# Layer-0 attention: the per-block target score and running-bound operands on the scalar and vector engines

A Trainium2 kernel in raw Bass, reviewed for correctness before it was run.

## The reference

~~~python
import numpy as np
import jax
import jax.numpy as jnp
def _softmax(x, axis=-1):
    return jax.nn.softmax(x, axis=axis)
def _gelu(x):
    return jax.nn.gelu(x, approximate=True)
def _silu(x):
    return jax.nn.silu(x)
def _sigmoid(x):
    return jax.nn.sigmoid(x)
def _layernorm(x, axis=-1, eps=1e-05):
    m = jnp.mean(x, axis=axis, keepdims=True)
    v = jnp.var(x, axis=axis, keepdims=True)
    return (x - m) / jnp.sqrt(v + eps)
def _scatter_add(tgt, idx, src, axis=0):
    return tgt.at[idx].add(src)
def _segment_sum(src, seg, n):
    return jax.ops.segment_sum(src, seg, n)
kernel_name = 'mk_gnn_preln_d4_gnn_r8_df7e54'
def setup_inputs(seed: int=0):
    np.random.seed(seed)
    _w = jnp.asarray
    def _rec_inputs():
        import jax
        import jax.numpy as jnp
        _gk = jax.random.key(seed)
        x = -0.000202 + 1 * jax.random.normal(jax.random.fold_in(_gk, 1), (12500, 64), jnp.float32)
        src = jax.random.randint(jax.random.fold_in(_gk, 2), (400000,), 0, 12500, jnp.int32)
        dst = jax.random.randint(jax.random.fold_in(_gk, 3), (400000,), 0, 12500, jnp.int32)
        _o = jnp.argsort(dst, stable=True)
        src = src[_o]
        dst = dst[_o]
        edge_attr_64 = -8.16379e-05 + 0.999858 * jax.random.normal(jax.random.fold_in(_gk, 12), (400000, 64), jnp.float32)
        edge_weight = jax.random.uniform(jax.random.fold_in(_gk, 14), (400000,), jnp.float32, 0.0, 1)
        edge_weight_n2 = jax.random.uniform(jax.random.fold_in(_gk, 15), (400000,), jnp.float32, 0.0, 1)
        return (x, src, dst, edge_attr_64, edge_weight, edge_weight_n2)
    x, src, dst, edge_attr_64, edge_weight, edge_weight_n2 = _rec_inputs()
    def _L0_gnn_setup():
        import jax, jax.numpy as jnp
        import numpy as np
        N = 12500
        E = 200000
        H = 64
        key = jax.random.key(seed)
        k1, k2, k3, k4, k5 = jax.random.split(key, 5)
        x = jax.random.normal(k1, (N, H), dtype=jnp.float32)
        src = jax.random.randint(k2, (E,), 0, N, dtype=jnp.int32)
        off = jax.random.randint(k3, (E,), 1, N, dtype=jnp.int32)
        dst = (src + off) % N
        edge_index = jnp.stack([src, dst])
        w_i = jax.random.normal(k4, (H,), dtype=jnp.float32) / np.sqrt(H)
        w_j = jax.random.normal(k5, (H,), dtype=jnp.float32) / np.sqrt(H)
        return {'x': x, 'edge_index': edge_index, 'w_i': w_i, 'w_j': w_j}
    _L0_gnn_all = _L0_gnn_setup()
    _L0_gnn_in = {k: v for k, v in _L0_gnn_all.items() if k in ('w_i', 'w_j')}
    del _L0_gnn_all
    def _L1_gnn_setup():
        import jax, jax.numpy as jnp
        import numpy as np
        N_NODES = 12500
        N_EDGES = 200000
        D_FEAT = 64
        key = jax.random.key(seed)
        k1, k2 = jax.random.split(key)
        x = jax.random.normal(k1, (N_NODES, D_FEAT), dtype=jnp.float32)
        edge_index = jax.random.randint(k2, (2, N_EDGES), 0, N_NODES, dtype=jnp.int64)
        return {'x': x, 'edge_index': edge_index}
    _L1_gnn_all = _L1_gnn_setup()
    _L1_gnn_in = {k: v for k, v in _L1_gnn_all.items() if k in ()}
    del _L1_gnn_all
    def _L2_gnn_setup():
        import jax, jax.numpy as jnp
        import numpy as np
        NUM_NODES = 12500
        EMBED_DIM = 64
        NUM_EDGES = 156250
        NUM_LAYERS = 3
        key = jax.random.key(seed)
        k1, k2 = jax.random.split(key)
        edge_index = jax.random.randint(k1, (2, NUM_EDGES), 0, NUM_NODES, dtype=jnp.int32)
        emb = 0.1 * jax.random.normal(k2, (NUM_NODES, EMBED_DIM), dtype=jnp.float32)
        return {'edge_index': edge_index, 'emb': emb}
    _L2_gnn_all = _L2_gnn_setup()
    _L2_gnn_in = {k: v for k, v in _L2_gnn_all.items() if k in ()}
    del _L2_gnn_all
    def _L3_gnn_setup():
        import jax, jax.numpy as jnp
        import numpy as np
        N_NODES = 12500
        N_PAIRS = 200000
        F = 64
        H = 4
        D = F // H
        key = jax.random.key(seed)
        ks = jax.random.split(key, 9)
        x = jax.random.normal(ks[0], (N_NODES, F), dtype=jnp.float32)
        w_ij = jax.random.normal(ks[1], (N_PAIRS, F), dtype=jnp.float32)
        phi_r_cut = jax.random.uniform(ks[2], (N_PAIRS,), dtype=jnp.float32)
        pair_mask = jnp.ones((N_PAIRS,), dtype=jnp.float32)
        Wq = jax.random.normal(ks[3], (H, D, D), dtype=jnp.float32) / np.sqrt(D)
        Wk = jax.random.normal(ks[4], (H, D, D), dtype=jnp.float32) / np.sqrt(D)
        Wv = jax.random.normal(ks[5], (H, D, D), dtype=jnp.float32) / np.sqrt(D)
        idx_i = jnp.sort(jax.random.randint(ks[6], (N_PAIRS,), 0, N_NODES)).astype(jnp.int64)
        idx_j = jax.random.randint(ks[7], (N_PAIRS,), 0, N_NODES).astype(jnp.int64)
        return {'x': x, 'w_ij': w_ij, 'phi_r_cut': phi_r_cut, 'pair_mask': pair_mask, 'Wq': Wq, 'Wk': Wk, 'Wv': Wv, 'idx_i': idx_i, 'idx_j': idx_j}
    _L3_gnn_all = _L3_gnn_setup()
    _L3_gnn_in = {k: v for k, v in _L3_gnn_all.items() if k in ('Wq', 'Wk', 'Wv')}
    del _L3_gnn_all
    return {'x': x, 'src': src, 'dst': dst, 'edge_attr_64': edge_attr_64, 'edge_weight': edge_weight, 'edge_weight_n2': edge_weight_n2, 'L0_gnn_w_i': _L0_gnn_in['w_i'], 'L0_gnn_w_j': _L0_gnn_in['w_j'], 'L3_gnn_Wq': _L3_gnn_in['Wq'], 'L3_gnn_Wk': _L3_gnn_in['Wk'], 'L3_gnn_Wv': _L3_gnn_in['Wv']}
def reference(x, src, dst, edge_attr_64, edge_weight, edge_weight_n2, L0_gnn_w_i, L0_gnn_w_j, L3_gnn_Wq, L3_gnn_Wk, L3_gnn_Wv):
    import jax
    import jax.numpy as jnp
    def _L0_gnn_ref(x, edge_index, w_i, w_j):
        import jax, jax.numpy as jnp
        import numpy as np
        N = 12500
        E = 200000
        H = 64
        n = x.shape[0]
        loops = jnp.arange(n, dtype=edge_index.dtype)
        src = jnp.concatenate([edge_index[0], loops])
        dst = jnp.concatenate([edge_index[1], loops])
        s_i = x @ w_i
        s_j = x @ w_j
        e = jax.nn.leaky_relu(s_i[dst] + s_j[src], 0.01)
        e_max = jax.ops.segment_max(e, dst, num_segments=n)
        e_exp = jnp.exp(e - e_max[dst])
        denom = jax.ops.segment_sum(e_exp, dst, num_segments=n)
        alpha = e_exp / denom[dst]
        out = jax.ops.segment_sum(alpha[:, None] * x[src], dst, num_segments=n)
        return jax.nn.relu(out)
    def _L1_gnn_ref(x, edge_index):
        import jax, jax.numpy as jnp
        import numpy as np
        N_NODES = 12500
        N_EDGES = 200000
        D_FEAT = 64
        N = x.shape[0]
        row, col = (edge_index[0], edge_index[1])
        w = jnp.where(row != col, jnp.ones((), x.dtype), jnp.zeros((), x.dtype))
        loop = jnp.arange(N, dtype=row.dtype)
        row_a = jnp.concatenate([row, loop])
        col_a = jnp.concatenate([col, loop])
        w_a = jnp.concatenate([w, jnp.ones((N,), x.dtype)])
        deg = jax.ops.segment_sum(w_a, row_a, num_segments=N)
        dinv = jnp.where(deg > 0, jax.lax.rsqrt(deg), jnp.zeros((), x.dtype))
        norm = dinv[row_a] * w_a * dinv[col_a]
        out = jax.ops.segment_sum(norm[:, None] * x[col_a], row_a, num_segments=N)
        return out
    def _L2_gnn_ref(edge_index, emb):
        import jax, jax.numpy as jnp
        import numpy as np
        NUM_NODES = 12500
        EMBED_DIM = 64
        NUM_EDGES = 156250
        NUM_LAYERS = 3
        n = emb.shape[0]
        row, col = (edge_index[0], edge_index[1])
        deg = jax.ops.segment_sum(jnp.ones((row.shape[0],), emb.dtype), col, num_segments=n)
        deg_inv_sqrt = jnp.where(deg > 0, jax.lax.rsqrt(jnp.maximum(deg, 1.0)), 0.0).astype(emb.dtype)
        norm = deg_inv_sqrt[row] * deg_inv_sqrt[col]
        x = emb
        acc = emb
        for _ in range(NUM_LAYERS):
            msgs = norm[:, None] * x[row]
            x = jax.ops.segment_sum(msgs, col, num_segments=n)
            acc = acc + x
        return acc / (NUM_LAYERS + 1)
    def _L3_gnn_ref(x, w_ij, phi_r_cut, pair_mask, Wq, Wk, Wv, idx_i, idx_j):
        import jax, jax.numpy as jnp
        import numpy as np
        N_NODES = 12500
        N_PAIRS = 200000
        F = 64
        H = 4
        D = F // H
        n, f = x.shape
        h, d, _ = Wq.shape
        xh = x.reshape(n, h, d)
        wh = w_ij.reshape(-1, h, d)
        q_i = jnp.einsum('nhd,hde->nhe', xh, Wq)[idx_i]
        k_j = jnp.einsum('nhd,hde->nhe', xh, Wk)[idx_j]
        alpha = (q_i * wh * k_j).sum(axis=-1) / jnp.sqrt(jnp.asarray(d, x.dtype))
        alpha = alpha * (pair_mask * phi_r_cut)[:, None]
        v_j = jnp.einsum('nhd,hde->nhe', xh, Wv)[idx_j]
        out = jax.ops.segment_sum(alpha[..., None] * v_j, idx_i, num_segments=n)
        return out.reshape(n, f)
    edge_index = jnp.stack([src, dst])
    h = jnp.maximum(_layernorm(x, axis=-1), 0.0)
    x = x + _L0_gnn_ref(h, edge_index, L0_gnn_w_i, L0_gnn_w_j)
    h = jnp.maximum(_layernorm(x, axis=-1), 0.0)
    x = x + _L1_gnn_ref(h, edge_index)
    h = jnp.maximum(_layernorm(x, axis=-1), 0.0)
    x = x + _L2_gnn_ref(edge_index, h)
    h = jnp.maximum(_layernorm(x, axis=-1), 0.0)
    x = x + _L3_gnn_ref(h, edge_attr_64, edge_weight, edge_weight_n2, L3_gnn_Wq, L3_gnn_Wk, L3_gnn_Wv, src, dst)
    return x
_drawn_inputs = setup_inputs
def setup_inputs(seed=0):
    import zlib
    import numpy as np
    out = dict(_drawn_inputs(seed))
    spreads = {}
    factors = {}
    for name, (base, spread) in spreads.items():
        noise = np.random.default_rng([zlib.crc32(name.encode()), seed]).standard_normal(out[name].shape)
        drawn = base * np.exp(spread * noise) if base else spread * noise
        out[name] = jnp.asarray(drawn.astype(out[name].dtype))
    for name, factor in factors.items():
        out[name] = (out[name] * factor).astype(out[name].dtype)
    return out
~~~

## The kernel before

This version passed the check below.

Parts that the change does not touch are left out, as marked.

~~~python
from contextlib import ExitStack
import concourse.bass as bass
from concourse import mybir
ALU = mybir.AluOpType
ACT = mybir.ActivationFunctionType
F32 = mybir.dt.float32
BF16 = mybir.dt.bfloat16
I32 = mybir.dt.int32
AX = mybir.AxisListType
P = 128
HUGE = 1.0e30
def gnn_four_layers(nc, x, src, dst, edge_attr, edge_weight, edge_weight2, w_i, w_j, Wq, Wk, Wv, out):
    N, F = x.shape
    E = src.shape[0]
    HEADS, D, _ = Wq.shape
    EPS = 1e-5
    NBLK = -(-N // P)
    REST = N - (NBLK - 1) * P
    ROWS = NBLK * P
    JT = 2
    GROUP = JT * P
    PT, PG = 8, 4
    NPART = 4
    most = E // GROUP + NBLK
    ITERS = -(-most // (NPART * PG))
    NG = ITERS * NPART * PG
    SLOTS = NG * GROUP
    RA = F + 4
    A_LO, A_LON, A_PHI, A_IDX = F, F + 1, F + 2, F + 3
    RB = 2
    T = E // P
    SC = 5
    CHUNKS = 5
    TURNS = T // (SC * CHUNKS)
    LOW = 8
    HIGH = -(-NBLK // LOW)
    CT = 25
    CTURNS = T // (CT * CHUNKS)
    assert CTURNS * CT * CHUNKS == T and HIGH <= 32
    assert T * P == E and TURNS * SC * CHUNKS == T and D * HEADS == F
    fileA = nc.dram_tensor("fileA", (SLOTS, RA), F32, kind="Internal").ap()
    fileB = nc.dram_tensor("fileB", (SLOTS + E + GROUP, RB), F32, kind="Internal").ap()
    blkfile = nc.dram_tensor("blkfile", (3, NG), I32, kind="Internal").ap()
    TABW = [F + 2, F, F, F, F, 2 * F]
    table = [nc.dram_tensor(f"table{l}", (ROWS, w), F32, kind="Internal").ap() for l, w in enumerate(TABW)]
    with ExitStack() as ctx:
        def sb(name, shape, dt=F32):
            return ctx.enter_context(nc.sbuf_tensor(name, shape, dt))
        def sem(name):
            return ctx.enter_context(nc.semaphore(name))
# ... lines 51 to 58 left out
        ones_b = sb("ones_b", [P, P], BF16)
        blkrow = sb("blkrow", [1, 2, NG], I32)
        blk_i = sb("blk_i", [P, 3, NG // P], I32)
        next_i = sb("next_i", [P, 1], I32)
# ... lines 63 to 82 left out
        BIG = NBLK * F
# ... lines 84 to 88 left out
        q_sb = area[:, 4 * BIG:5 * BIG].rearrange("p (b f) -> p b f", f=F)
        acc1 = area[:, 2 * BIG:2 * BIG + NBLK * (F + 1)].rearrange("p (b f) -> p b f", f=F + 1)
        hs = area[:, 3 * BIG + NBLK:3 * BIG + NBLK + NBLK * (F + 2)].rearrange("p (b f) -> p b f", f=F + 2)
        node0 = area[:, 5 * BIG - NG:5 * BIG]
        rowrow = area[0:1, 5 * BIG - 2 * NG:5 * BIG - NG].bitcast(I32)
        cut = [0]
        def carve(n):
            a = area[:, cut[0]:cut[0] + n]
            cut[0] += n
            return a
        srcI = carve(T).bitcast(I32)
        dstI = carve(T).bitcast(I32)
        phi = carve(T)
        TB = T + 1
        keys = carve(2 * TB // 2 + 1).bitcast(BF16)[:, 0:2 * TB].rearrange("p (k t) -> p k t", k=2)
        los = carve(3 * TB // 2 + 1).bitcast(BF16)[:, 0:3 * TB].rearrange("p (k t) -> p k t", k=3)
        lowkeys = carve(2 * TB // 2 + 1).bitcast(BF16)[:, 0:2 * TB].rearrange("p (k t) -> p k t", k=2)
        FILL = NG * JT // 64
        fillA = carve(FILL * RA).rearrange("p (r c) -> p r c", c=RA)
        fillB = carve(FILL * RB).rearrange("p (r c) -> p r c", c=RB)
        ends = carve(2 * T)
        phi2 = ends[:, 0:T]
        work_i = ends[:, T:2 * T].bitcast(I32)
        ends = ends.rearrange("p (t c) -> p t c", c=RB)
        assert cut[0] <= 5 * BIG and FILL * 64 == NG * JT
        PIECE = PT * P
        ring = sb("ring", [P, CHUNKS * SC * P + CHUNKS * SC * NBLK])
        ohlo = ring[:, 0:CHUNKS * SC * P].bitcast(BF16).rearrange("p (c t k n) -> p c t k n", c=CHUNKS, t=SC, k=2)
        ohkey = ring[:, CHUNKS * SC * P:CHUNKS * SC * (P + NBLK)].bitcast(BF16).rearrange(
            "p (c t k b) -> p c t k b", c=CHUNKS, t=SC, k=2)
        pos = sb("pos", [P, CHUNKS, SC, 2])
        posI = sb("posI", [P, CHUNKS, SC, 2], I32)
        trash = sb("trash", [P, 2, NBLK])
        BATCHES = [(0, 1), (2, 3, 4)]
        NB = len(BATCHES)
        assert sum(map(len, BATCHES)) == SC
        rowB = sb("rowB", [P, CHUNKS, SC, RB])
        rec_area = sb("rec_area", [P, NPART * PT * RA])
        rowA = rec_area[:, 0:CHUNKS * SC * RA].rearrange("p (c t w) -> p c t w", c=CHUNKS, t=SC)
        CW = 64 + 2 * LOW
        ohcount = ring[:, 0:CHUNKS * CT * CW // 2].bitcast(BF16).rearrange("p (c t w) -> p c t w", c=CHUNKS, t=CT)
        rec = rec_area[:, :].rearrange("p (q t w) -> p q t w", q=NPART, t=PT)
        recB = sb("recB", [P, NPART, PT, RB])
        gat = sb("gat", [P, NPART, PT, 2 * F])
        highkeys = gat[:, :, :, :].rearrange("p q t w -> p (q t w)")[:, 0:TB].bitcast(BF16).rearrange("p (k t) -> p k t", k=2)
        oh = ring[:, 0:4 * PIECE].rearrange("p (r t n) -> p r t n", r=4, t=PT)
        ohT = ring[:, 4 * PIECE:5 * PIECE].rearrange("p (t n) -> p t n", t=PT)
        mask, scores, probs = oh[:, 0, :, :], ohT, oh[:, 1, :, :]
        nscore = ring[:, 2 * PIECE:4 * PIECE].rearrange("p (r n) -> p r n", r=2)
        nodes = sb("nodes", [P, NBLK, 2])
        pair = sb("pair", [P, PG, 2])
        other = sb("other", [P, PG, PG])
        cand = sb("cand", [P, PG, PG])
        gmax = sb("gmax", [P, PG])
        glow = sb("glow", [P, PG])
        lowest = sb("lowest", [P, PG])
        fall = sb("fall", [P, PG])
        fac = sb("fac", [P, 2, PG])
        work = sb("work", [P, 3 * PT * F])
        msg = work[:, 0:2 * PT * F].rearrange("p (r t f) -> p r t f", r=2, t=PT)
        msg2 = work[:, 2 * PT * F:3 * PT * F].rearrange("p (t f) -> p t f", t=PT)
        alpha = sb("alpha", [P, PT, HEADS])
        two = sb("two", [P, 2 * F])
        hT = sb("hT", [P, 2 * F])
        products = work[:, 0:SC * 2 * NBLK].rearrange("p (t k b) -> p t k b", t=SC, k=2)
        count_b = work[:, 0:NBLK]
        shift = work[:, NBLK:2 * NBLK]
        row_l = work[:, 2 * NBLK:2 * NBLK + NG // P]
        row_s = work[:, 2 * NBLK + NG // P:2 * NBLK + 2 * (NG // P)]
        spread = work[0:64, 3 * NBLK:3 * NBLK + 2 * HIGH * LOW].rearrange("p (k h l) -> p k h l", k=2, h=HIGH)
        ones_f = work[0:64, 7 * NBLK:7 * NBLK + P]
        bank = [ctx.enter_context(nc.psum_tensor(f"bank{b}", [P, 512], F32)) for b in range(8)]
        def sems(name, n):
            return [sem(f"{name}{k}") for k in range(n)]
        s_iota = sem("s_iota")
        s_in = sem("s_in")
        s_xin = sem("s_xin")
        s_x0 = sem("s_x0")
        s_win = sem("s_win")
        s_w0 = sem("s_w0")
        s_const = sem("s_const")
        s_ends = sem("s_ends")
        s_endsout = sem("s_endsout")
        s_unsorted = sem("s_unsorted")
        s_sorted = sem("s_sorted")
        s_order = sem("s_order")
        s_name = sem("s_name")
        s_fillsrc = sem("s_fillsrc")
        s_fill = sem("s_fill")
        s_dve = sem("s_dve")
        s_ckey = sems("s_ckey", CHUNKS)
        s_cnt = sems("s_cnt", CHUNKS)
        s_spread = sem("s_spread")
        s_counts = sem("s_counts")
        s_start = sem("s_start")
        s_blki = sem("s_blki")
        s_blk = sem("s_blk")
        s_skey = sems("s_skey", CHUNKS)
        s_rank = sem("s_rank")
        s_read = sem("s_read")
        s_chunk = sems("s_chunk", CHUNKS)
# ... lines 190 to 206 left out
        s_zt = sem("s_zt")
        s_pair = sem("s_pair")
        s_t = sem("s_t")
        s_l = sem("s_l")
        s_low = sem("s_low")
        s_p = sem("s_p")
        s_pt = sem("s_pt")
# ... lines 214 to 227 left out
        PASSES = ["B", "A", "B", "B", "B", "A"]
        LAST = len(PASSES) - 1
        NPP = ITERS * NPART
        LOADS = [16 * (PG if kind == "B" else JT if l == 1 else 1) for l, kind in enumerate(PASSES)]
        LOADED = [sum(LOADS[:l]) * ITERS for l in range(len(PASSES))]
# ... lines 233 to 250 left out
        def _(sp):
# ... lines 252 to 278 left out
            def load_chunks(i):
                for c in range(CHUNKS):
                    if not isfirst(i):
                        sp.wait_ge(s_scA[c], i * (SC * 16))
                    sp.dma_start(rowA[:, c, :, 0:F], ea[:, bass.ds(i * (SC * CHUNKS) + c * SC, SC), :]).then_inc(s_wld[c], 16)
            turns(sp, TURNS, load_chunks)
            for c in range(CHUNKS):
# ... lines 286 to 294 left out
            sp.dma_start(node0.bitcast(I32), blkfile[1, :].partition_broadcast(P)).then_inc(s_blk, 16)
            sp.dma_start(blkrow[:, :, :], blkfile[0:2, :].unsqueeze(0)).then_inc(s_blk, 16)
            sp.wait_ge(s_x0, 1)
            sp.dma_start(x_sb[:, 0:NBLK - 1, :], node_rows(x[0:(NBLK - 1) * P, :])).then_inc(s_xin, 16)
            sp.dma_start(x_sb[0:REST, NBLK - 1, :], x[(NBLK - 1) * P:N, :]).then_inc(s_xin, 16)
            sp.wait_ge(s_blk, 6 * 16)
            rowreg = [sp.alloc_register(f"row{k}") for k in range(PG)]
            for l, kind in enumerate(PASSES):
                sp.wait_ge(s_y, l + 1)
# ... lines 304 to 314 left out
                def load_parts(i):
                    for q in range(NPART):
# ... lines 317 to 319 left out
                        if kind == "B":
                            sp.load(rowreg, rowrow[:, bass.ds(g, PG)])
                            for k in range(PG):
                                row = sp.snap(rowreg[k], min_val=0, max_val=SLOTS + E)
                                sp.dma_start(recB[:, q, JT * k:JT * k + JT, :].rearrange("p j c -> p (j c)"),
                                             fileB[bass.ds(row, GROUP), :].rearrange("(p j) c -> p (j c)", j=JT)).then_inc(s_rec[q], 16)
                        elif l == LAST:
                            sp.dma_start(rec[:, q, :, :].rearrange("p (g j) c -> p g (j c)", j=JT),
                                         fileA_v[:, bass.ds(g, PG), :, :].rearrange("p g j c -> p g (j c)")).then_inc(s_rec[q], 16)
                        else:
                            for j in range(JT):
                                sp.dma_start(rec[:, q, :, F:RA].rearrange("p (g j) c -> p g j c", j=JT)[:, :, j, :],
                                             fileA_v[:, bass.ds(g, PG), j, F:RA]).then_inc(s_rec[q], 16)
                turns(sp, ITERS, load_parts, first=int(l == 0))
            sp.wait_ge(s_y, LAST + 2)
# ... lines 335 to 338 left out
        def _(pool):
# ... lines 340 to 344 left out
            def rows_out(into_b):
                with pool.Fori(0, TURNS) as i:
                    for c in range(CHUNKS):
# ... lines 348 to 351 left out
                        for t in range(SC):
                            pool.indirect_dma_start(fileA, bass.IndirectOffsetOnAxis(ap=posI[:, c, t, 0:1], axis=0),
                                                    rowA[:, c, t, :], None).then_inc(s_scA[c], 16)
                            if into_b:
                                pool.indirect_dma_start(fileB, bass.IndirectOffsetOnAxis(ap=posI[:, c, t, 1:2], axis=0),
                                                        rowB[:, c, t, :], None).then_inc(s_scB[c], 16)
                        if not into_b:
                            pool.sem_inc(s_scB[c], SC * 16)
            order = pool.alloc_register("order")
            pool.load(order, in_order_i[0:1, 0:1])
            with pool.If_eq(order, 0):
                rows_out(True)
            with pool.Else():
                rows_out(False)
            for l, kind in enumerate(PASSES):
                index = recB[:, :, :, 1:2] if kind == "B" else rec[:, :, :, A_IDX:A_IDX + 1]
                pool.wait_ge(s_tab, 32 * (l + 1))
                with pool.Fori(0, ITERS) as i:
                    for q in range(NPART):
                        pool.wait_ge(s_rec[q], i * LOADS[l] + (LOADED[l] + LOADS[l]))
                        pool.sem_inc(s_go, 1)
                        for t in range(PT):
                            pool.indirect_dma_start(gat[:, q, t, 0:TABW[l]], None, table[l], bass.IndirectOffsetOnAxis(
                                ap=index[:, q, t, :].bitcast(I32), axis=0)).then_inc(s_gat[l // 3][q], 16)
        @block.tensor
        def _(pe):
# ... lines 378 to 458 left out
            def project(weights, width, n0):
                def pair(i):
                    pe.wait_ge(s_two, i + (n0 + 1))
                    nc.tensor.transpose(bank[0][:, 0:P], two[:, :], ident[:, :]).then_inc(s_tr, 1)
# ... lines 463 to 465 left out
                    nc.tensor.matmul(bank[1][:, 0:width], hT[:, :], weights, start=True, stop=True).then_inc(s_pr, 1)
                turns(pe, NBLK // 2, pair)
            pe.wait_ge(s_win, 24 * 16)
            project(Wqk[:, :, :, :].rearrange("p b k f -> p (b k f)"), 4 * F, 0)
            pe.wait_ge(s_prc, NBLK // 2)
            breg = [pe.alloc_register(f"block{k}") for k in range(PG)]
            def ones_back(i, q):
                pe.wait_ge(s_oh, i * NPART + (LAST * NPP + q + 1))
                for t in range(PT):
                    mm = nc.tensor.transpose(bank[t // 4][:, t % 4 * P:t % 4 * P + P], oh[:, q, t, :], ident[:, :])
                mm.then_inc(s_oT, 1)
            def edge_queries(i, q):
                n = i * NPART + q
                pe.load(breg, blkrow[0:1, 0, bass.ds(i * (NPART * PG) + q * PG, PG)])
                blocks = [pe.snap(r, min_val=0, max_val=NBLK - 1) for r in breg]
                pe.wait_ge(s_oTc, n + 1)
                for t in range(PT):
                    mm = nc.tensor.matmul(bank[2][:, t * F:t * F + F], ohT[:, t, :],
                                          q_sb[:, bass.ds(blocks[t // JT], 1), :].rearrange("p b f -> p (b f)"),
                                          start=True, stop=True)
                mm.then_inc(s_qg, 1)
            def pairs(i):
                for q in range(NPART):
                    new, old = part_after(i, q, 1), part_before(i, q, 1)
                    if new:
                        ones_back(*new)
                    if old:
                        sums(LAST, *old, oh[:, old[1], :, :], msg[:, old[1] % 2, :, :])
                    pe.wait_ge(s_msg, i * NPART + q + 1)
                    if new:
                        edge_queries(*new)
            ones_back(0, 0)
            edge_queries(0, 0)
            turns(pe, ITERS, pairs, first=1, last=1)
            sums(LAST, ITERS - 1, NPART - 1, oh[:, NPART - 1, :, :], msg[:, (NPART - 1) % 2, :, :])
            project(Wvb[:, :, :].rearrange("p b f -> p (b f)"), 2 * F, NBLK // 2)
        @block.scalar
        def _(act):
            act.wait_ge(s_const, 1)
            def put_together(i):
                for c in range(CHUNKS):
                    if not isfirst(i):
                        act.wait_ge(s_scA[c], i * (SC * 16))
                        act.wait_ge(s_scB[c], i * (SC * 16))
                    cols = bass.ds(i * (SC * CHUNKS) + c * SC, SC)
                    nc.scalar.copy(rowA[:, c, :, A_LO], los[:, 2, cols])
                    nc.scalar.copy(rowA[:, c, :, A_LON], los[:, 0, cols])
                    nc.scalar.copy(rowA[:, c, :, A_PHI], phi[:, cols])
                    nc.scalar.copy(rowA[:, c, :, A_IDX].bitcast(I32), dstI[:, cols])
                    nc.scalar.copy(rowB[:, c, :, 0], dstI[:, cols])
                    nc.scalar.copy(rowB[:, c, :, 1].bitcast(I32), srcI[:, cols]).then_inc(s_rows[c], 1)
            turns(act, TURNS, put_together)
            def root(n, rows):
                act.wait_ge(s_var, n)
                nc.scalar.activation(stat[:, rows, :], stat[:, rows, :], ACT.Sqrt).then_inc(s_root, 1)
            root(1, slice(0, 2))
            root(2, slice(1, 2))
            def exponentials(i, q):
                act.wait_ge(s_l, i * NPART + q + 1)
                nc.scalar.activation(fac[:, q % 2, :], fall[:, :], ACT.Exp)
                for k in range(PG):
                    g = nscore[:, q % 2, k * GROUP:k * GROUP + GROUP]
                    a = nc.scalar.activation(g, g, ACT.Exp, bias=lowest[:, k:k + 1])
                a.then_inc(s_p, 1)
            def exponentials_out(i, q, first=False):
                n = i * NPART + q
                act.wait_ge(s_pt, n + 1)
                if not first:
                    act.wait_ge(s_agg, n)
                for r in range(2):
                    a = nc.scalar.copy(probs[:, 4 * r:4 * r + 4, :].rearrange("p t n -> p (t n)"), bank[2 + r][:, :])
                a.then_inc(s_ptc, 1)
            def attend(i):
                for q in range(NPART):
                    n = i * NPART + q
                    if part_before(i, q, 2):
                        exponentials_out(*part_before(i, q, 2), first=isfirst(i) and q == 2)
                    act.wait_ge(s_oh, n + 1)
                    if part_before(i, q, 1):
                        act.wait_ge(s_zt, n)
                    act.wait_ge(s_gat[0][q], i * (16 * PT) + 16 * PT)
                    for t in range(PT):
                        a = nc.scalar.activation(scores[:, t, :], mask[:, t, :], ACT.Identity,
                                                 bias=gat[:, q, t, F + 1:F + 2], scale=-HUGE)
                    a.then_inc(s_msk, 1)
                    if part_before(i, q, 1):
                        exponentials(*part_before(i, q, 1))
                    act.wait_ge(s_zt, n + 1)
                    act.wait_ge(s_pair, n + 1)
                    for k in range(PG):
                        a = nc.scalar.activation(nscore[:, q % 2, k * GROUP:k * GROUP + GROUP],
                                                 bank[k // 2][:, k % 2 * GROUP:k % 2 * GROUP + GROUP],
                                                 ACT.Identity, bias=pair[:, k, 0:1])
                    a.then_inc(s_t, 1)
            turns(act, ITERS, attend)
            exponentials_out(ITERS - 1, NPART - 2)
            exponentials(ITERS - 1, NPART - 1)
            exponentials_out(ITERS - 1, NPART - 1)
            def project(source, n0):
                def pair(i):
                    nc.scalar.copy(two[:, :].rearrange("p (b f) -> p b f", b=2),
                                   source[:, bass.ds(i * 2, 2), :]).then_inc(s_two, 1)
                    act.wait_ge(s_tr, i + (n0 + 1))
                    if n0 > 0 or not isfirst(i):
                        act.wait_ge(s_pr, i + n0)
                    nc.scalar.copy(hT[:, :], bank[0][:, 0:P]).then_inc(s_trc, 1)
                turns(act, NBLK // 2, pair)
            root(3, slice(1, 2))
            root(4, slice(1, 2))
            root(5, slice(1, 2))
            act.wait_ge(s_m, 1)
            project(h_sb, 0)
            def ones_out(i):
                for q in range(NPART):
                    n = i * NPART + q
                    act.wait_ge(s_oT, n + 1)
                    if not (isfirst(i) and q == 0):
                        act.wait_ge(s_qg, n)
                    for b in range(2):
                        a = nc.scalar.copy(ohT[:, 4 * b:4 * b + 4, :].rearrange("p t n -> p (t n)"), bank[b][:, :])
                    a.then_inc(s_oTc, 1)
            turns(act, ITERS, ones_out)
            act.wait_ge(s_accd, 1)
            project(acc, NBLK // 2)
        @block.vector
        def _(v):
            done = [0]
            def nth():
                done[0] += 1
                return done[0]
            v.wait_ge(s_iota, 3)
            nc.vector.tensor_copy(iota[:, :], iota_i[:, :]).then_inc(s_dve, 1)
            v.wait_ge(s_dve, nth())
            nc.vector.tensor_copy(part[:, :], part_i[:, :]).then_inc(s_dve, 1)
            v.wait_ge(s_dve, nth())
            nc.vector.tensor_copy(gnum[:, :], gnum_i[:, :])
            nc.vector.tensor_copy(iota_b[:, :], iota_i[:, :])
            nc.vector.tensor_scalar(ident[:, :], iota[:, :], part[:, 0:1], None, ALU.is_equal)
            nc.vector.tensor_scalar(before[:, :], iota[:, :], part[:, 0:1], None, ALU.is_gt)
            nc.vector.tensor_scalar(upto[:, :], iota[:, :], part[:, 0:1], None, ALU.is_le)
            nc.vector.memset(ones_b[:, :], 1.0)
            nc.vector.memset(zeros_b[:, :], 0.0)
            nc.vector.memset(Wqk[:, :, :, :], 0.0)
# ... lines 609 to 650 left out
            def ones_by_block(c, i):
                cols = bass.ds(i * (SC * CHUNKS) + c * SC, SC)
                for k in range(2):
                    last = nc.vector.tensor_tensor(
# ... lines 655 to 657 left out
            def count(i):
                for c in range(CHUNKS):
                    if not isfirst(i):
                        v.wait_ge(s_cnt[c], i)
                    cols = bass.ds(i * (CT * CHUNKS) + c * CT, CT)
                    for k in range(2):
                        nc.vector.tensor_tensor(
# ... lines 665 to 697 left out
            for k in range(2):
                nc.vector.tensor_tensor_scan(start[:, k, :], cntf[:, k, :], zeros_b[:, 0:NBLK], 0.0, ALU.add, ALU.add).then_inc(s_dve, 1)
                v.wait_ge(s_dve, nth())
            nc.vector.tensor_tensor(start[:, :, :], start[:, :, :], cntf[:, :, :], ALU.subtract).then_inc(s_dve, 1)
            v.wait_ge(s_dve, nth())
            nc.vector.tensor_scalar(start_rows, start[:, :, :].rearrange("p k b -> p (k b)"), float(GROUP), None,
# ... lines 704 to 708 left out
            GC = NG // P
# ... lines 710 to 724 left out
            v.wait_ge(s_dve, nth())
            nc.vector.tensor_scalar(row_s, row_s, float(E), float(SLOTS), ALU.min, ALU.add).then_inc(s_dve, 1)
            v.wait_ge(s_dve, nth())
            nc.vector.tensor_tensor(row_s, row_s, row_l, ALU.subtract).then_inc(s_dve, 1)
            v.wait_ge(s_dve, nth())
            nc.vector.scalar_tensor_tensor(row_s, row_s, in_order[:, 0:1], row_l, ALU.mult, ALU.add).then_inc(s_dve, 1)
# ... lines 731 to 739 left out
            def nodes_of(i, c):
                cols = bass.ds(i * (SC * CHUNKS) + c * SC, SC)
                for k in range(2):
                    last = nc.vector.tensor_tensor(
# ... lines 744 to 799 left out
            def layernorm():
# ... lines 801 to 818 left out
                v.wait_ge(s_dve, nth())
            breg = [v.alloc_register(f"vblock{k}") for k in range(PG)]
            def load_blocks(kind, i, q):
                which = 0 if kind == "A" else 1
                v.load(breg, blkrow[0:1, which, bass.ds(i * (NPART * PG) + q * PG, PG)])
                return [v.snap(r, min_val=0, max_val=NBLK - 1) for r in breg]
            def ones_by_node(names, op, q):
                nc.vector.tensor_tensor(oh[:, q, :, :], iota[:, :].unsqueeze(1).broadcast_to((P, PT, P)),
# ... lines 827 to 838 left out
            nc.vector.tensor_tensor(trash[:, 0, :], stat[:, 0, :], stat[:, 1, :], ALU.add).then_inc(s_dve, 1)
            v.wait_ge(s_dve, nth())
            nc.vector.scalar_tensor_tensor(trash[:, 1, :], trash[:, 0, :], 0.01, trash[:, 0, :], ALU.mult, ALU.max).then_inc(s_dve, 1)
            v.wait_ge(s_dve, nth())
            nc.vector.tensor_scalar(nodes[:, :, 1], trash[:, 1, :], -1.0, None, ALU.mult)
            nc.vector.tensor_copy(nodes[:, :, 0], stat[:, 0, :])
            nc.vector.memset(acc1[:, :, F:F + 1], 1.0)
            nc.vector.tensor_copy(acc1[:, :, 0:F], h_sb)
            nc.vector.memset(hs[:, :, F:F + 1], 1.0)
            nc.vector.tensor_copy(hs[:, :, F + 1], stat[:, 1, :])
            nc.vector.tensor_copy(hs[:, :, 0:F], h_sb).then_inc(s_dve, 1)
            v.wait_ge(s_dve, nth())
            v.sem_inc(s_y, 1)
            def name_targets(l, i, q):
                v.wait_ge(s_rec[q], i * LOADS[l] + (LOADED[l] + LOADS[l]))
                names = recB[:, q, :, 0].rearrange("p (g j) -> p g j", j=JT)
                first = node0[:, bass.ds(i * (NPART * PG) + q * PG, PG)]
                nc.vector.tensor_tensor(names, names, first.unsqueeze(2).broadcast_to((P, PG, JT)), ALU.subtract).then_inc(s_name, 1)
                v.wait_ge(s_name, i * NPART + (PASSES[:l].count("B") * NPP + q + 1))
            held = [[v.alloc_register(f"vheld{q}_{k}") for k in range(PG)] for q in range(NPART)]
            def hold_blocks(i, q):
                v.load(held[q], blkrow[0:1, 1, bass.ds(i * (NPART * PG) + q * PG, PG)])
            def held_blocks(q):
                return [v.snap(r, min_val=0, max_val=NBLK - 1) for r in held[q]]
            def masks(i, q):
                n = i * NPART + q
                name_targets(0, i, q)
                if not (isinstance(n, int) and n == 0):
                    v.wait_ge(s_msk, n)
                nc.vector.tensor_tensor(mask, iota[:, :].unsqueeze(1).broadcast_to((P, PT, P)),
                                        recB[:, q, :, 0].unsqueeze(2).broadcast_to((P, PT, P)), ALU.not_equal).then_inc(s_oh, 1)
            def maxima(i, q):
                n = i * NPART + q
                STEPS = 11
                g = i * (NPART * PG) + q * PG
                b = held_blocks(q)
                mine = node0[:, bass.ds(g, PG)]
                nc.vector.tensor_tensor(other[:, :, :], mine.unsqueeze(2).broadcast_to((P, PG, PG)),
                                        mine.unsqueeze(1).broadcast_to((P, PG, PG)), ALU.not_equal).then_inc(s_low, 1)
                v.wait_ge(s_t, n + 1)
                e = nscore[:, q % 2, :]
                nc.vector.scalar_tensor_tensor(e, e, 0.01, e, ALU.mult, ALU.max).then_inc(s_low, 1)
                v.wait_ge(s_low, n * STEPS + 2)
                nc.vector.tensor_reduce(gmax[:, :], e.rearrange("p (k e) -> p k e", k=PG), AX.X, ALU.max).then_inc(s_low, 1)
                v.wait_ge(s_low, n * STEPS + 3)
                nc.vector.scalar_tensor_tensor(cand[:, :, :], other[:, :, :], HUGE, gmax[:, :].unsqueeze(1).broadcast_to((P, PG, PG)),
                                               ALU.mult, ALU.subtract).then_inc(s_low, 1)
                v.wait_ge(s_low, n * STEPS + 4)
                nc.vector.tensor_reduce(glow[:, :], cand[:, :, :], AX.X, ALU.min).then_inc(s_low, 1)
                v.wait_ge(s_low, n * STEPS + 5)
                nc.vector.tensor_tensor(lowest[:, :], glow[:, :], pair[:, :, 1], ALU.min).then_inc(s_low, 1)
                v.wait_ge(s_low, n * STEPS + 6)
                nc.vector.tensor_tensor(fall[:, :], lowest[:, :], pair[:, :, 1], ALU.subtract).then_inc(s_low, 1)
                v.wait_ge(s_low, n * STEPS + 7)
                after_first = other[:, :, :].rearrange("p k j -> p (k j)")[:, PG:PG * PG:PG + 1]
                nc.vector.tensor_tensor(fall[:, 1:PG], fall[:, 1:PG], after_first, ALU.mult).then_inc(s_l, 1)
                old = part_before(i, q, 1)
                if old:
                    b_old = held_blocks(old[1])
                    v.wait_ge(s_agg, n)
                for k in range(PG):
                    if k:
                        v.wait_ge(s_low, n * STEPS + (7 + k))
                    nc.vector.tensor_scalar(nodes[:, bass.ds(b[k], 1), 1], lowest[:, k:k + 1], 1.0, None, ALU.mult).then_inc(s_low, 1)
                    if old:
                        add_weighted(*old, k, b_old[k])
                v.wait_ge(s_low, n * STEPS + (7 + PG))
            def add_weighted(i, q, k, b):
                W = F + 1
                n = i * NPART + q
                if not (isinstance(n, int) and n * PG + k == 0):
                    v.wait_ge(s_acc, n * PG + k)
                here = acc1[:, bass.ds(b, 1), :].rearrange("p b f -> p (b f)")
                nc.vector.scalar_tensor_tensor(here, here, fac[:, q % 2, k:k + 1], bank[4 + q % 2][:, k * W:k * W + W],
                                               ALU.mult, ALU.add).then_inc(s_acc, 1)
            def attend(i):
                for q in range(NPART):
                    n = i * NPART + q
                    if part_before(i, q, 1):
                        maxima(*part_before(i, q, 1))
                        v.wait_ge(s_l, n)
                    b = held_blocks(q)
                    for k in range(PG):
                        a = nc.vector.tensor_copy(pair[:, k, :], nodes[:, bass.ds(b[k], 1), :].rearrange("p b c -> p (b c)"))
                    a.then_inc(s_pair, 1)
                    new = part_after(i, q, 1)
                    if new:
                        masks(*new)
                        hold_blocks(*new)
            masks(0, 0)
            hold_blocks(0, 0)
            turns(v, ITERS, attend, last=1)
            maxima(ITERS - 1, NPART - 1)
            b_last = held_blocks(NPART - 1)
            v.wait_ge(s_agg, NPP)
            for k in range(PG):
                add_weighted(ITERS - 1, NPART - 1, k, b_last[k])
            v.wait_ge(s_acc, NPP * PG)
            nc.vector.reciprocal(stat[:, 3, :], acc1[:, :, F]).then_inc(s_dve, 1)
            v.wait_ge(s_dve, nth())
            nc.vector.tensor_tensor(h_sb, acc1[:, :, 0:F], by_node(stat[:, 3, :]), ALU.mult).then_inc(s_dve, 1)
            v.wait_ge(s_dve, nth())
            nc.vector.scalar_tensor_tensor(x_sb, h_sb, 0.0, x_sb, ALU.max, ALU.add).then_inc(s_dve, 1)
            v.wait_ge(s_dve, nth())
            def plain(l, names):
                with v.Fori(0, ITERS) as i:
                    for q in range(NPART):
                        n = i * NPART + (l * NPP + q)
                        b = load_blocks(PASSES[l], i, q)
                        if PASSES[l] == "B":
                            name_targets(l, i, q)
                        else:
                            v.wait_ge(s_rec[q], i * LOADS[l] + (LOADED[l] + LOADS[l]))
                        ones_by_node(names[:, q, :], ALU.is_equal, q)
                        v.wait_ge(s_agg, n + 1)
                        add_sums(l, n, q, b)
            def add_sums(l, n, q, b):
                for k in range(PG):
                    here = acc[:, bass.ds(b[k], 1), :].rearrange("p b f -> p (b f)")
                    nc.vector.tensor_tensor(here, here, bank[4 + q % 2][:, k * F:k * F + F], ALU.add).then_inc(s_acc, 1)
                    v.wait_ge(s_acc, n * PG + (k + 1))
            layernorm()
            nc.vector.tensor_tensor(tmp, h_sb, by_node(dinv1[:, :]), ALU.mult).then_inc(s_dve, 1)
            v.wait_ge(s_dve, nth())
            nc.vector.tensor_copy(acc, tmp).then_inc(s_dve, 1)
            v.wait_ge(s_dve, nth())
            v.sem_inc(s_y, 1)
            plain(1, rec[:, :, :, A_LON])
            nc.vector.tensor_tensor(acc, acc, by_node(dinv1[:, :]), ALU.mult).then_inc(s_dve, 1)
            v.wait_ge(s_dve, nth())
            nc.vector.tensor_tensor(x_sb, x_sb, acc, ALU.add).then_inc(s_dve, 1)
            v.wait_ge(s_dve, nth())
            layernorm()
            nc.vector.tensor_tensor(tmp, h_sb, by_node(dinv2[:, :]), ALU.mult).then_inc(s_dve, 1)
# ... lines 973 to 990 left out
            with v.Fori(0, NBLK // 2) as i:
                v.wait_ge(s_pr, i + 1)
                both = bank[1][:, 0:4 * F].rearrange("p (b k f) -> p b k f", b=2, k=2)
                nc.vector.tensor_copy(q_sb[:, bass.ds(i * 2, 2), :], both[:, :, 0, :])
                nc.vector.tensor_copy(tmp[:, bass.ds(i * 2, 2), :], both[:, :, 1, :]).then_inc(s_prc, 1)
            v.wait_ge(s_prc, NBLK // 2)
            v.sem_inc(s_y, 1)
            SCALE = float(D) ** -0.5
# ... lines 999 to 1001 left out
            def pairs(i):
                STEPS = 4
# ... lines 1004 to 1034 left out
            with v.Fori(0, NBLK // 2) as i:
                v.wait_ge(s_pr, i + (NBLK // 2 + 1))
                xs = x_sb[:, bass.ds(i * 2, 2), :]
                nc.vector.tensor_tensor(xs, xs, bank[1][:, 0:2 * F].rearrange("p (b f) -> p b f", b=2), ALU.add).then_inc(s_prc, 1)
            v.wait_ge(s_prc, NBLK)
            v.sem_inc(s_y, 1)
_INS = ["x", "src", "dst", "edge_attr_64", "edge_weight", "edge_weight_n2",
        "L0_gnn_w_i", "L0_gnn_w_j", "L3_gnn_Wq", "L3_gnn_Wk", "L3_gnn_Wv"]
def kernel(**inputs):
# ... lines 1044 to 1049 left out
    for name in _INS:
        a = np.ascontiguousarray(inputs[name])
        arrays[f"in_{name}"] = a
        args.append(nc.dram_tensor(f"in_{name}", a.shape, mb.dt.from_np(a.dtype), kind="ExternalInput").ap())
    args.append(nc.dram_tensor("out_x", inputs["x"].shape, mb.dt.float32, kind="ExternalOutput").ap())
# ... lines 1055 to 1058 left out
~~~

## The change

In the layer-0 softmax pass, the vector engine used to copy both values of each block's `nodes` row into `pair`, and the scalar engine waited for that copy before it could move the scores out of PSUM. Column 0 of `nodes` never changes during the pass, so the scalar engine now loads the block numbers itself and uses `nodes[:, block, 0]` directly as the bias. Only the running bound in column 1 is still copied, into the smaller `high` tile, and the vector engine alone uses it. This takes one cross-engine wait off the scalar engine's path, so PSUM can be emptied before the vector engine has finished the previous part.

~~~diff
--- before.py
+++ after.py
@@ -135,9 +135,9 @@
         ohT = ring[:, 4 * PIECE:5 * PIECE].rearrange("p (t n) -> p t n", t=PT)
         mask, scores, probs = oh[:, 0, :, :], ohT, oh[:, 1, :, :]
         nscore = ring[:, 2 * PIECE:4 * PIECE].rearrange("p (r n) -> p r n", r=2)
         nodes = sb("nodes", [P, NBLK, 2])
-        pair = sb("pair", [P, PG, 2])
+        high = sb("high", [P, PG])
         other = sb("other", [P, PG, PG])
         cand = sb("cand", [P, PG, PG])
         gmax = sb("gmax", [P, PG])
         glow = sb("glow", [P, PG])
@@ -519,8 +519,9 @@
                 act.wait_ge(s_var, n)
                 nc.scalar.activation(stat[:, rows, :], stat[:, rows, :], ACT.Sqrt).then_inc(s_root, 1)
             root(1, slice(0, 2))
             root(2, slice(1, 2))
+            areg = [act.alloc_register(f"ablock{k}") for k in range(PG)]
             def exponentials(i, q):
                 act.wait_ge(s_l, i * NPART + q + 1)
                 nc.scalar.activation(fac[:, q % 2, :], fall[:, :], ACT.Exp)
                 for k in range(PG):
@@ -547,16 +548,17 @@
                     for t in range(PT):
                         a = nc.scalar.activation(scores[:, t, :], mask[:, t, :], ACT.Identity,
                                                  bias=gat[:, q, t, F + 1:F + 2], scale=-HUGE)
                     a.then_inc(s_msk, 1)
+                    act.load(areg, blkrow[0:1, 1, bass.ds(i * (NPART * PG) + q * PG, PG)])
                     if part_before(i, q, 1):
                         exponentials(*part_before(i, q, 1))
+                    own = [act.snap(r, min_val=0, max_val=NBLK - 1) for r in areg]
                     act.wait_ge(s_zt, n + 1)
-                    act.wait_ge(s_pair, n + 1)
                     for k in range(PG):
                         a = nc.scalar.activation(nscore[:, q % 2, k * GROUP:k * GROUP + GROUP],
                                                  bank[k // 2][:, k % 2 * GROUP:k % 2 * GROUP + GROUP],
-                                                 ACT.Identity, bias=pair[:, k, 0:1])
+                                                 ACT.Identity, bias=nodes[:, bass.ds(own[k], 1), 0])
                     a.then_inc(s_t, 1)
             turns(act, ITERS, attend)
             exponentials_out(ITERS - 1, NPART - 2)
             exponentials(ITERS - 1, NPART - 1)
@@ -885,11 +887,12 @@
                                                ALU.mult, ALU.subtract).then_inc(s_low, 1)
                 v.wait_ge(s_low, n * STEPS + 4)
                 nc.vector.tensor_reduce(glow[:, :], cand[:, :, :], AX.X, ALU.min).then_inc(s_low, 1)
                 v.wait_ge(s_low, n * STEPS + 5)
-                nc.vector.tensor_tensor(lowest[:, :], glow[:, :], pair[:, :, 1], ALU.min).then_inc(s_low, 1)
+                v.wait_ge(s_pair, n + 1)
+                nc.vector.tensor_tensor(lowest[:, :], glow[:, :], high[:, :], ALU.min).then_inc(s_low, 1)
                 v.wait_ge(s_low, n * STEPS + 6)
-                nc.vector.tensor_tensor(fall[:, :], lowest[:, :], pair[:, :, 1], ALU.subtract).then_inc(s_low, 1)
+                nc.vector.tensor_tensor(fall[:, :], lowest[:, :], high[:, :], ALU.subtract).then_inc(s_low, 1)
                 v.wait_ge(s_low, n * STEPS + 7)
                 after_first = other[:, :, :].rearrange("p k j -> p (k j)")[:, PG:PG * PG:PG + 1]
                 nc.vector.tensor_tensor(fall[:, 1:PG], fall[:, 1:PG], after_first, ALU.mult).then_inc(s_l, 1)
                 old = part_before(i, q, 1)
@@ -918,9 +921,9 @@
                         maxima(*part_before(i, q, 1))
                         v.wait_ge(s_l, n)
                     b = held_blocks(q)
                     for k in range(PG):
-                        a = nc.vector.tensor_copy(pair[:, k, :], nodes[:, bass.ds(b[k], 1), :].rearrange("p b c -> p (b c)"))
+                        a = nc.vector.tensor_copy(high[:, k:k + 1], nodes[:, bass.ds(b[k], 1), 1])
                     a.then_inc(s_pair, 1)
                     new = part_after(i, q, 1)
                     if new:
                         masks(*new)
~~~

## The check

The check is the build for the chip, then a run in the instruction-level simulator with its race detector on. The run must end, and the outputs must be finite and agree with the reference within bounds. The ways it can end:

A. it passes
B. a data race: two accesses to the same memory (SBUF, PSUM or DRAM) that nothing orders, a PSUM bank conflict among them
C. a semaphore race: a wait that different increments can meet, or an increment or clear that is not ordered with a wait and can change what the wait sees
D. deadlock or hang: instructions wait on each other for ever, whether the build finds the cycle, the simulator stops, or the run times out
E. NaN or inf turns up in an output or on the way
F. wrong values: finite, but they differ from the reference by more than the check allows
G. a read of memory that was never written or still holds another tile's data, or an access out of bounds
H. the build refuses the kernel: no space, an operand or instruction that the hardware rules do not allow, or a check of the builder such as low-precision accumulation
I. the chip stops the program with an error

## The review, before the run

Write n for the part number `i * NPART + q`.

**`nodes` column 0, DVE write to ACT read.** The writer is `tensor_copy(nodes[:, :, 0], stat[:, 0, :])`. The last instruction of that group increments `s_dve`, and DVE waits for it before `masks(0, 0)`. ACT no longer waits on `s_pair`, but it still executes `act.wait_ge(s_oh, n + 1)` earlier in the same trip. `s_oh` comes from `masks`, which follows that DVE wait, so the order holds from n = 0.

**`nodes` column 1 against column 0.** In `maxima(n-1)` DVE writes `nodes[:, bass.ds(b[k], 1), 1]`, possibly while ACT reads `nodes[:, bass.ds(own[k], 1), 0]`. These are different 4-byte words, so only a coarse race check would object. The version that passed already had such neighbours. ACT read `h_sb[:, bass.ds(i * 2, 2), :]` while DVE wrote register-addressed slices of `q_sb`, another view of `area`. The columns of `rowA` were also filled by a DMA and by ACT side by side.

**`blkrow` for the new `act.load`.** It is filled by a DMA counted on `s_blk`. SP waits `s_blk` to 96 before issuing the record loads. Those raise `s_rec[q]`, DVE waits for it in `name_targets`, then `s_oh` reaches ACT. The load sits after that wait. Row 1 is the row that `hold_blocks` uses, so `own[k]` equals `b[k]`. PE and DVE already load with the same loop-dependent slice.

**Registers.** `areg` is reloaded each trip, after the previous trip's four activations in ACT program order. It is snapped before use, with no reload in between.

**`high`.** Only DVE touches it.
- The four copies for part n end in `s_pair` = n+1, and `maxima(n)` waits for exactly n+1. The tail call has n+1 = NPP, which equals the total number of increments.
- The copies for n+1 come after `maxima(n)` has waited `s_low` to `n * STEPS + 7`, which covers both reads.
- The increments in `maxima` are unchanged: 7 plus PG = 11 = STEPS.

**What the removed ACT wait might also have ordered.**
- `nscore[:, q % 2]` is rewritten at n. Its DVE user in part n-2 is covered by `exponentials(n-1)` waiting `s_l` to n. PE's transposes are covered by `exponentials_out(n-2)` waiting `s_pt` to n-1.
- `lowest` and `fall`: `maxima(n+1)` waits `s_t` to n+2 before overwriting them, and ACT runs `exponentials(n)` before that increment.
- `fac[:, n % 2]` is written by `exponentials(n)` after `s_l` reaches n+1. That lies behind `add_weighted(n-2)` in DVE order.
- Banks 4 and 5: sums for n need `exponentials_out(n)` in ACT trip n+2. ACT trip n+1 waited `s_oh` to n+2, which is behind `maxima(n-1)` and its read of the bank for n-2.
- Banks 0 and 1: ACT still waits `s_zt` to n+1. The mask work for n+1 follows the reads in ACT order.

ACT can run ahead only through the evacuation of n and `exponentials_out(n-1)`. The next `s_oh` wait then holds it.

**Deadlock.** DVE's wait on `s_pair` is met by its own earlier instruction. ACT has one wait fewer, so no cycle is added.

**Shapes and numerics.** `nodes[:, bass.ds(own[k], 1), 0]` is [P, 1] fp32, like the old `pair[:, k, 0:1]`, and holds the same value. `high[:, k:k+1]` matches its source, and `high[:, :]` is [P, PG], like `pair[:, :, 1]`. The arithmetic is unchanged.

**Least trusted place.** The bias is now a pointer operand whose address comes from a register. Visible code uses register addresses for tensor inputs and outputs, but every pointer scalar shown is static, as in `bias=lowest[:, k:k+1]`. A builder restriction here would refuse the kernel. A use of `pair` left in an omitted line would do the same. No shown line suggests either.

Chances: A 83%, B 5%, C 1%, D 1%, E 1%, F 2%, G 1%, H 5%, I 1%.

Forecast: A

## The result

The version passed the check.

## Why

Write n for the part number `i * NPART + q`. The version built, ran to the end with the race detector on, and agreed with the reference. What follows explains that result from the code; none of the slips named below was run.

**The order that the removed wait used to carry.** In the earlier version ACT waited `s_pair` to n+1 before emptying part n into `nscore`, then raised `s_t`. `maxima(n)` waits `v.wait_ge(s_t, n + 1)` before it reads the copied bound. So DVE's read of its own `pair` was ordered through ACT. With ACT's wait gone, `s_t` no longer implies `s_pair`. The change puts the order back on DVE itself: `v.wait_ge(s_pair, n + 1)` stands before the first read of `high`. The copies into `high` and its reads are a same-engine write and read. `maxima(n)` also waits on `s_low` increments of instructions that DVE issues after the copies, so the new line may not be their only cover, but it names the write directly. The Trainium skill, "VectorE: DVE Perf Modes", says that program order alone does not make such a read safe.

**Reuse of `high`.** One tile serves every part. Its copies for part n+1 are issued after `maxima(n)`, which waits `s_low` to `n * STEPS + 7`, past both reads. `maxima` still raises `s_low` by 7 plus PG = 4, so `STEPS = 11` holds. `s_pair` rises once per part, and the tail call waits for NPP, the total.

**The direct bias read.** ACT may read `nodes[:, bass.ds(own[k], 1), 0]` for part n while `maxima(n-1)` still writes `nodes[:, bass.ds(b[k], 1), 1]`. The `s_l` increment that lets ACT through comes before those writes. Neighbouring parts may name the same block. The two columns are separate fp32 words, and column 0 is written only before the pass in the lines shown. Moving the column 1 read to ACT in the same way would have been a race and could have used an old bound. The bound must be copied after `maxima(n-1)` has waited `s_low` to `n * STEPS + (7 + PG)` with its own number, and the `high` copies are.

**First use of column 0.** `act.wait_ge(s_oh, n + 1)` remains. `s_oh` is raised by `masks`, which follows DVE's wait for the initial fill of `nodes`.

**Block numbers.** `act.load` takes row 1 of `blkrow`, at the same offset as `hold_blocks`, so `own[k]` and `b[k]` name the same block. Row 0, which `load_blocks` uses for kind "A", could have named other blocks and so given their scores. The load comes after the `s_oh` wait, which is behind `s_rec` and so behind the DMAs that fill `blkrow`. The registers are loaded once per part and used within it.

**How far ACT can now run.** It empties part n and runs `exponentials_out(n-1)`. The next trip's `s_oh` wait needs `masks(n+1)`, which DVE issues after `maxima(n-1)`. `nscore[:, q % 2]` is free by then: `exponentials(n-1)` waited `s_l` to n, and `exponentials_out(n-2)` waited `s_pt` to n-1. `lowest` and `fall` are protected because `maxima(n)` waits `s_t` to n+1, after ACT has read them in `exponentials(n-1)`.

**Not settled.** The result does not show whether the column 0 read and column 1 write ever overlapped in simulated time. It gives no speed. PE's `sums` and the score transposes with their wait are in omitted lines.

## On a chip

The pass does not show a chip run of an ACT activation whose bias address comes from a register, nor of ACT reading one word of `nodes` while DVE writes the neighbouring word; nothing shown settles either. The operand's offset within `nodes` is a multiple of four bytes by the code (two fp32 words per block). If `nodes` itself starts on a four-byte boundary, this meets the element-size rule on the Trainium skill page "SBUF — State Buffer".

## The review in hindsight

The forecast of A was right. The deciding step was the list headed "What the removed ACT wait might also have ordered": it took each buffer in turn and named the remaining wait that covers it, then bounded how far ACT can run by the `s_oh` wait. The separation of column 0, constant through the pass, from column 1, which is rewritten, closed the data-race suspicion.

One point is thin. The review says that only DVE touches `high` and that `maxima(n)` "waits for exactly n+1", but not what that wait replaces. Before the change the order ran through ACT: `s_pair`, then `s_t`, then DVE. The edit cut that chain, and the new `v.wait_ge(s_pair, n + 1)` states the order directly on DVE, beside the `s_low` waits that follow the copies in DVE's program.

Its least trusted place, a register-addressed bias, was a reasonable doubt. The build and the simulator accepted it.

## What to carry to other kernels

When a cross-engine wait is removed, list every later wait that relied on it indirectly, including an engine's reads of its own earlier writes. A chain out to another engine and back may have been their only order. The Trainium skill, "VectorE: DVE Perf Modes", says a same-engine read after write needs more than program order, so look on that engine for a wait that covers the write, and add one if there is none. When a copy is replaced by a direct read, check that the words read are constant while the other engine still writes beside them.
